# A change to a kernel

A Trainium2 kernel in Tile for eight cores. Each change is traced through the code before it is run; then its result is given, and at the end why.

## The inputs

From the reference program:

~~~python
kernel_name = 'mk_flamingo_gated_d1_seqx_r8_05314f'
~~~

The reference program's inputs, by name, type and shape, before any split over the cores:

~~~text
x: bfloat16 [8, 56, 128]
ctx_1024: bfloat16 [8, 1500, 128]
g_xattn: bfloat16 [1]
g_ffn: bfloat16 [1]
L0_xattn_w_q: bfloat16 [128, 1024]
L0_xattn_w_k: bfloat16 [128, 1024]
L0_xattn_w_v: bfloat16 [128, 1024]
L0_xattn_w_o: bfloat16 [1024, 128]
L0_ffn_router_w: bfloat16 [128, 14]
L0_ffn_rms_w: bfloat16 [14, 128]
L0_ffn_w1: bfloat16 [14, 128, 256]
L0_ffn_w2: bfloat16 [14, 256, 128]
L0_ffn_rms_w_s: bfloat16 [2, 128]
L0_ffn_w1_s: bfloat16 [2, 128, 256]
L0_ffn_w2_s: bfloat16 [2, 256, 128]
~~~

## The kernel

This version passes the check below.

~~~python
import concourse.bass as bass
import concourse.tile as tile
from concourse import mybir
F32 = mybir.dt.float32
BF16 = mybir.dt.bfloat16
ACT = mybir.ActivationFunctionType
ALU = mybir.AluOpType
AX = mybir.AxisListType
ET = mybir.EngineType
T = 56
D = 128
E_R = 14
E_S = 2
EPS_LN = 1e-5
EPS_RMS = 1.1920929e-07
EPS_GATE = 1e-9
def input_shard_spec():
    core = ("core_a", "core_b", "hbm")
    return {"x": (core, None, None), "ctx_1024": (core, None, None)}
def kernel(tc, ins, outs):
    nc = tc.nc
    with nc.allow_low_precision(reason="bf16 operands of matmuls"):
        with tc.sbuf_pool(name="sb", bufs=1) as sb, tc.psum_pool(name="ps", bufs=1) as ps:
            with tc.manual_schedule(engines={ET.PE, ET.Activation, ET.DVE, ET.SP}):
                _body(tc, nc, ins, outs[0], sb, ps)
def _body(tc, nc, ins, out, sb, ps):
    def st(shape, dt, name):
        return sb.tile(shape, dt, name=name)
    V, S, G, PE = nc.vector, nc.scalar, nc.gpsimd, nc.tensor
    x = st([T, D], BF16, "x")
    ctx = st([D, D], BF16, "ctx")
    wq = [st([D, 512], BF16, f"wq{c}") for c in range(2)]
    wk = [st([D, 512], BF16, f"wk{c}") for c in range(2)]
    wv = st([D, 1024], BF16, "wv")
    wo = st([D, 4, 2, D], BF16, "wo")
    w1 = st([D, 16, 256], BF16, "w1")
    w2 = st([D, 16, 256], BF16, "w2")
    rw = st([D, E_R], BF16, "rw")
    W1, W2 = ins["L0_ffn_w1"], ins["L0_ffn_w2"]
    W1S, W2S = ins["L0_ffn_w1_s"], ins["L0_ffn_w2_s"]
    nc.sync.dma_start(out=x[:], in_=ins["x"][0, :, :])
    nc.sync.dma_start(out=ctx[:], in_=ins["ctx_1024"][0, 0:D, :])
    for c in range(2):
        cs = slice(512 * c, 512 * c + 512)
        nc.sync.dma_start(out=wk[c][:], in_=ins["L0_xattn_w_k"][:, cs])
        nc.sync.dma_start(out=wq[c][:], in_=ins["L0_xattn_w_q"][:, cs])
    nc.sync.dma_start(out=wv[:], in_=ins["L0_xattn_w_v"][:, :])
    nc.sync.dma_start(out=wo[:], in_=ins["L0_xattn_w_o"][:, :].rearrange("(c p t) d -> p c t d", p=D, t=2))
    nc.sync.dma_start(out=rw[:], in_=ins["L0_ffn_router_w"][:, :])
    nc.sync.dma_start(out=w1[:, 0:2], in_=W1S[:, :, :].rearrange("e d f -> d e f"))
    for a in (0, 7):
        nc.sync.dma_start(out=w1[:, 2 + a:9 + a], in_=W1[a:a + 7, :, :].rearrange("e d f -> d e f"))
    nc.sync.dma_start(out=w2[:, 0:2], in_=W2S[:, :, :].rearrange("e (p c) d -> p e (c d)", c=2))
    for a in (0, 7):
        nc.sync.dma_start(out=w2[:, 2 + a:9 + a], in_=W2[a:a + 7, :, :].rearrange("e (p c) d -> p e (c d)", c=2))
    S.preload_act_table_set("natural_log_exp_and_others")
    identf = st([D, D], F32, "identf")
    mask = st([D, 2, 64], BF16, "mask")
    rmsw = st([16, D], BF16, "rmsw")
    gb = st([D, 2], BF16, "gb")
    V.memset(mask[:].rearrange("p a b -> p (a b)").bitcast(F32), 0.0)
    with tc.manual_schedule(engines={ET.Pool}):
        G.memset(identf[:], 0.0)
        G.affine_select(out=identf[:], in_=identf[:], compare_op=ALU.not_equal, fill=1.0,
                        base=0, pattern=[[-1, D]], channel_multiplier=1)
        G.affine_select(out=mask[:], in_=mask[:], compare_op=ALU.is_ge, fill=-100.0,
                        base=0, pattern=[[0, 2], [-1, 64]], channel_multiplier=1)
        G.dma_start(out=gb[:, 0:1], in_=ins["g_xattn"][:].unsqueeze(0).to_broadcast([D, 1]))
        G.dma_start(out=gb[:, 1:2], in_=ins["g_ffn"][:].unsqueeze(0).to_broadcast([D, 1]))
        G.dma_start(out=rmsw[0:2, :], in_=ins["L0_ffn_rms_w_s"][:, :])
        G.dma_start(out=rmsw[2:16, :], in_=ins["L0_ffn_rms_w"][:, :])
    warm = st([D, D], BF16, "warm")
    V.memset(warm[:].bitcast(F32), 0.0)
    def keep_warm(dst, n):
        for _ in range(n):
            PE.matmul(dst[:], warm[:], warm[:], start=True, stop=True)
    cst = st([T, 4], F32, "cst")
    e12 = EPS_LN * EPS_RMS / (1.0 + EPS_RMS)
    for j, v in enumerate((EPS_LN, e12, -0.5)):
        V.memset(cst[:, j:j + 1], v)
    eps1, eps12, mhalf = cst[:, 0:1], cst[:, 1:2], cst[:, 2:3]
    bones = st([D, 2], BF16, "bones")
    V.memset(bones[:], 0.0)
    V.memset(bones[0:64, 0:1], 1.0)
    V.memset(bones[64:128, 1:2], 1.0)
    kz = [st([D, 4, T], BF16, f"k{c}") for c in range(2)]
    vt = st([D, 4, 2, 64], BF16, "vt")
    i100 = st([D, 2, 64], BF16, "i100")
    i2 = st([D, T], BF16, "i2")
    r1 = st([D, 1], BF16, "r1")
    rb_ = st([D, 1], BF16, "r2b")
    xc = st([D, D], BF16, "xc")
    xc2 = st([D, D], BF16, "xc2")
    xct = st([D, D], BF16, "xct")
    me = st([D, E_R], BF16, "me")
    for t in (xc, r1, rb_, xc2, xct, me):
        V.memset(t[:], 0.0)
    ident = st([D, D], BF16, "ident")
    V.memset(vt[:, :, :, T:64], 0.0)
    i56f = identf[0:T, 0:T]
    i56 = ident[0:T, 0:T]
    i8 = st([D, T], BF16, "i8")
    V.tensor_scalar(i100[:], identf[:, None, 0:64].to_broadcast([D, 2, 64]), 100.0, None, ALU.mult)
    V.tensor_copy(ident[:], identf[:])
    V.tensor_scalar(i8[:], identf[:, 0:T], 0.125, None, ALU.mult)
    V.tensor_tensor(i2[:], identf[:, 0:T], identf[:, 64:64 + T], ALU.add)
    def stats(src, name):
        s6 = st([T, 6], F32, name + "6")
        mv = st([T, 2], F32, name + "mv")
        V.bn_stats(s6[:], src)
        V.bn_aggr(mv[:], s6[:])
        return mv
    def rsqrt(r, var, eps, name):
        l = st([T, 1], F32, name + "l")
        S.activation(l[:], var, ACT.Ln, bias=eps)
        S.activation(r, l[:], ACT.Exp, scale=-0.5)
    def mtile(shape, dt, name, bufs=2):
        return ps.tile(shape, dt, name=name, tag="m", bufs=bufs)
    sA = [ps.tile([D, 4, T], F32, name=f"s{c}", tag="s", bufs=2) for c in range(2)]
    sT = [ps.tile([D, 4, T], F32, name=f"st{c}", tag="t", bufs=2) for c in range(2)]
    def mask_s(c):
        PE.matmul(sA[c][:], i100[:].rearrange("p a b -> p (a b)"), mask[:, 0:1, 0:T].to_broadcast([D, 4, T]),
                  start=True, stop=False)
    def mask_t(c):
        PE.matmul(sT[c][:], mask[:].rearrange("q a k -> q (a k)"),
                  i100[:, 0:1, 0:T].to_broadcast([D, 4, T]), start=True, stop=False)
    mv1 = stats(x[:], "s1")
    V.tensor_scalar(xc[0:T], x[:], mv1[:, 0:1], None, ALU.subtract)
    fl0 = ps.tile([D, D], F32, name="fl0", tag="p", bufs=2)
    keep_warm(fl0, 9)
    mask_s(0)
    keep_warm(fl0, 4)
    ctp = mtile([D, T], F32, "ctp")
    PE.matmul(ctp[:], ctx[:], ident[:, 0:T], start=True, stop=True)
    rsqrt(r1[0:T], mv1[:, 1:2], eps1, "r1")
    ct = st([D, T], BF16, "ct")
    V.tensor_copy(ct[:], ctp[:])
    keep_warm(fl0, 3)
    xtp = mtile([D, T], F32, "xtp")
    PE.matmul(xtp[:], xc[:], ident[:, 0:T], start=True, stop=True)
    xt = st([D, T], BF16, "xt")
    V.tensor_copy(xt[:], xtp[:])
    mask_t(0)
    rbs = st([D, T], F32, "rbs")
    q = [st([D, 4, T], BF16, f"q{c}") for c in range(2)]
    def proj_k(c):
        kp = ps.tile([D, 4, T], F32, name=f"kp{c}", tag="p", bufs=2)
        for p in range(4):
            PE.matmul(kp[:, p, :], wk[c][:, p * D:(p + 1) * D], ct[:], start=True, stop=True)
        S.copy(kz[c][:], kp[:])
    def proj_q(c):
        qp = ps.tile([D, 4, T], F32, name=f"qp{c}", tag="p", bufs=2)
        for p in range(4):
            PE.matmul(qp[:, p, :], wq[c][:, p * D:(p + 1) * D], xt[:], start=True, stop=True)
        V.tensor_tensor(q[c][:], qp[:], rbs[:, None, :].to_broadcast([D, 4, T]), ALU.mult)
    lo_hi = (slice(0, 64), slice(64, 128))
    rows = (slice(0, T), slice(64, 64 + T))
    def scores(c):
        for p in range(4):
            for a in range(2):
                PE.matmul(sA[c][rows[a], p, :], q[c][lo_hi[a], p, :], kz[c][lo_hi[a], p, :],
                          start=False, stop=(p == 3))
    def scores_t(c):
        for p in range(4):
            for a in range(2):
                PE.matmul(sT[c][rows[a], p, :], kz[c][lo_hi[a], p, :], q[c][lo_hi[a], p, :],
                          start=False, stop=False)
    nm, e, pn = [None] * 2, [None] * 2, [None] * 2
    def negmax(c):
        nm[c] = st([D, 4], BF16, f"nm{c}")
        V.tensor_reduce(nm[c][:], sA[c][:], axis=AX.X, op=ALU.max, negate=True)
    def add_max(c):
        for p in range(4):
            for a in range(2):
                PE.matmul(sT[c][rows[a], p, :], nm[c][rows[a], p:p + 1].to_broadcast([T, T]), i2[rows[a], :],
                          start=False, stop=(p == 3))
    def expo(c):
        e[c] = st([D, 4, T], BF16, f"e{c}")
        S.activation(e[c][:], sT[c][:], ACT.Exp)
    def norm1(c):
        z = mtile([T, 8], F32, f"z{c}")
        for j in range(4):
            PE.matmul(z[:, 2 * j:2 * j + 2], e[c][:, j, :], bones[:], start=True, stop=True)
        r = st([T, 8], BF16, f"r{c}")
        V.reciprocal(r[:], z[:])
        return r
    def norm2(c, r):
        rb = ps.tile([D, 4, T], F32, name=f"rb{c}", tag="s", bufs=2)
        for a in range(2):
            for p in range(4):
                PE.matmul(rb[64 * a:64 * a + 64, p, :], r[:, 2 * p + a:2 * p + a + 1].to_broadcast([T, 64]), i56,
                          start=True, stop=True)
        pn[c] = st([D, 4, T], BF16, f"pn{c}")
        V.tensor_tensor(pn[c][:], e[c][:], rb[:], ALU.mult)
    proj_k(0)
    rbp = mtile([D, T], F32, "rbp")
    PE.matmul(rbp[:], r1[:].to_broadcast([D, D]), i8[:], start=True, stop=True)
    V.tensor_copy(rbs[:], rbp[:])
    flm = mtile([D, D], F32, "flm")
    keep_warm(flm, 1)
    proj_q(0)
    mask_s(1)
    keep_warm(flm, 1)
    mask_t(1)
    proj_k(1)
    proj_q(1)
    scores(0)
    negmax(0)
    scores_t(0)
    vp = ps.tile([D, 4, 2, T], F32, name="vp", tag="p", bufs=2)
    for c in range(4):
        for t in range(2):
            PE.matmul(vp[:, c, t, :], wv[:, 2 * D * c + t:2 * D * (c + 1):2], ct[:], start=True, stop=True)
    S.copy(vt[:, :, :, 0:T], vp[:])
    scores(1)
    negmax(1)
    add_max(0)
    expo(0)
    scores_t(1)
    u = [st([D, 4, D], BF16, f"u{k}") for k in range(2)]
    ups = [ps.tile([D, 4, D], F32, name=f"up{k}", tag="p", bufs=2) for k in range(2)]
    def make_u(cs):
        for c in cs:
            for t in range(2):
                for g in range(4):
                    r32 = slice(32 * g, 32 * g + 32)
                    PE.matmul(ups[g // 2][lo_hi[g % 2], c, :], vt[r32, c, t, :], wo[r32, c, t, :],
                              start=(t == 0), stop=(t == 1), tile_position=(32 * g, 64 * (g % 2)))
    make_u((0, 1))
    add_max(1)
    rr0 = norm1(0)
    expo(1)
    make_u((2, 3))
    for k in range(2):
        S.copy(u[k][:], ups[k][:])
    rr1 = norm1(1)
    norm2(0, rr0)
    norm2(1, rr1)
    rtp = mtile([D, 16], BF16, "rtp")
    PE.transpose(rtp[:], rmsw[:], ident[0:16, 0:16])
    rt = st([D, 16], BF16, "rt")
    S.copy(rt[:], rtp[:])
    rwx = st([D, 16, T], BF16, "rwx")
    G.tensor_copy(rwx[:], rt[:].unsqueeze(2).to_broadcast([D, 16, T]))
    fl3 = ps.tile([D, D], F32, name="fl3", tag="t", bufs=2)
    keep_warm(fl3, 2)
    tg = st([D, 2], F32, "tg")
    eg = st([D, 2], F32, "eg")
    S.activation(eg[:], gb[:], ACT.Exp, scale=2.0)
    V.tensor_scalar(eg[:], eg[:], 1.0, None, ALU.add)
    V.reciprocal(eg[:], eg[:])
    V.tensor_scalar(tg[:], eg[:], -2.0, 1.0, ALU.mult, ALU.add)
    o = ps.tile([T, D], F32, name="o", tag="s", bufs=2)
    for i, p in enumerate((0, 2, 1, 3, 4, 6, 5, 7)):
        PE.matmul(o[:], pn[p // 4][:, p % 4, :], u[p % 2][:, p // 2, :], start=(i == 0), stop=(i == 7))
    x2 = st([T, D], F32, "x2")
    V.scalar_tensor_tensor(x2[:], o[:], tg[0:T, 0:1], x[:], ALU.mult, ALU.add)
    fl4 = ps.tile([D, D], F32, name="fl4", tag="s", bufs=2)
    keep_warm(fl4, 16)
    mv2 = stats(x2[:], "s2")
    V.tensor_scalar(xc2[0:T], x2[:], mv2[:, 0:1], None, ALU.subtract)
    seen = st([D, 1], BF16, "seen")
    V.tensor_copy(seen[:], rwx[:, 0, 0:1])
    rsqrt(rb_[0:T], mv2[:, 1:2], eps12, "r2")
    S.preload_act_table_set("silu_and_others")
    htp = mtile([D, T], F32, "htp")
    PE.matmul(htp[:], xc2[:], ident[:, 0:T], start=True, stop=True)
    va = st([T, 1], F32, "va")
    ra_ = st([T, 1], F32, "r2a")
    G.tensor_tensor(va[:], mv2[:, 1:2], eps1, ALU.add)
    G.tensor_tensor(ra_[:], va[:], mhalf, ALU.pow)
    V.tensor_copy(xct[:, 0:T], htp[:])
    rbp2 = mtile([D, T], F32, "rbp2")
    PE.matmul(rbp2[:], rb_[:].to_broadcast([D, D]), ident[:, 0:T], start=True, stop=True)
    lp = mtile([D, E_R], F32, "lp")
    PE.matmul(lp[:], xct[:], rw[:], start=True, stop=True)
    ys = st([D, 16, T], BF16, "ys")
    ht = st([D, T], BF16, "ht")
    def scale_y(i):
        V.tensor_tensor(ys[:, 4 * i:4 * i + 4, :], ht[:, None, :].to_broadcast([D, 4, T]),
                        rwx[:, 4 * i:4 * i + 4, :], ALU.mult)
    keep_warm(fl4, 6)
    m8 = st([T, 8], F32, "m8")
    mid = st([T, 1], F32, "mid")
    dl = st([T, E_R], F32, "dl")
    sel = st([T, E_R], F32, "sel")
    uu = st([T, E_R], F32, "uu")
    th = st([T, E_R], F32, "th")
    V.tensor_tensor(ht[:], xct[:, 0:T], rbp2[:], ALU.mult)
    V.max(m8[:], lp[0:T])
    scale_y(0)
    V.tensor_scalar(mid[:], m8[:, 0:1], m8[:, 1:2], -0.5, ALU.add, ALU.mult)
    scale_y(1)
    lgm = st([T, E_R], F32, "lgm")
    V.tensor_scalar(lgm[:], lp[0:T], mid[:], ra_[:], ALU.add, ALU.mult)
    V.tensor_scalar(sel[:], lp[0:T], m8[:, 1:2], None, ALU.is_ge)
    S.activation(uu[:], lgm[:], ACT.Tanh)
    V.scalar_tensor_tensor(me[0:T], uu[:], 1.0, sel[:], ALU.add, ALU.mult)
    scale_y(2)
    V.tensor_scalar(dl[:], lp[0:T], m8[:, 0:1], ra_[:], ALU.subtract, ALU.mult)
    scale_y(3)
    hps, hs, hg = [], [], []
    def ffn1(i):
        hp = ps.tile([D, 4, 2, T], F32, name=f"hp{i}", tag="p" if i < 2 else "t", bufs=2)
        for j in range(4):
            for c in range(2):
                PE.matmul(hp[:, j, c, :], w1[:, 4 * i + j, c::2], ys[:, 4 * i + j, :], start=True, stop=True)
        hps.append(hp)
    gs3 = st([D, 4, T], BF16, "gs3")
    gbc = []
    def gates(lo, hi, tag):
        g = ps.tile([D, hi - lo, T], F32, name=f"g{lo}", tag=tag, bufs=2)
        for ex_ in range(lo, hi):
            PE.matmul(g[:, ex_ - lo, :], me[:, ex_ - 2:ex_ - 1].to_broadcast([D, D]), ident[:, 0:T],
                      start=True, stop=True)
        gbc.append(g)
    def silu(i):
        s = st([D, 4, 2, T], BF16, f"hs{i}")
        S.activation(s[:], hps[i][:], ACT.Silu)
        hs.append(s)
    ffn1(0)
    ffn1(1)
    gates(2, 8, "s")
    gates(8, 12, "s")
    ffn1(2)
    ffn1(3)
    silu(0)
    gates(12, 16, "p")
    S.activation(th[:], dl[:], ACT.Tanh, scale=0.5)
    silu(1)
    silu(2)
    S.copy(gs3[:], gbc[2][:])
    silu(3)
    osh = mtile([T, D], F32, "osh")
    for ex_ in range(2):
        for c in range(2):
            PE.matmul(osh[:], hs[0][:, ex_, c, :], w2[:, ex_, c * D:(c + 1) * D],
                      start=(ex_ + c == 0), stop=(ex_ + c == 2))
    dn = st([T, E_R], F32, "dn")
    ex = st([T, E_R], F32, "ex")
    junk = st([T, E_R], F32, "junk")
    zz = st([T, 2], F32, "zz")
    rd = st([T, 1], F32, "rd")
    rn = st([T, 1], F32, "rn")
    xs = st([T, D], F32, "xs")
    def gate(i):
        lo = 2 if i == 0 else 0
        g = st([D, 4, 2, T], BF16, f"hg{i}")
        gsrc = (gbc[0][:, 0:2, :], gbc[0][:, 2:6, :], gbc[1][:], gs3[:])[i]
        V.tensor_tensor(g[:, lo:], hs[i][:, lo:],
                        gsrc.unsqueeze(2).to_broadcast([D, 4 - lo, 2, T]), ALU.mult)
        hg.append(g)
    V.tensor_scalar(dn[:], th[:], -1.0, 1.0, ALU.mult, ALU.add)
    gate(0)
    V.reciprocal(dn[:], dn[:])
    gate(1)
    V.scalar_tensor_tensor(ex[:], th[:], 1.0, dn[:], ALU.add, ALU.mult, accum_out=zz[:, 0:1])
    gate(2)
    V.scalar_tensor_tensor(junk[:], ex[:], 1.0, sel[:], ALU.mult, ALU.mult, accum_out=zz[:, 1:2])
    gate(3)
    V.tensor_scalar(rd[:], zz[:, 0:1], EPS_GATE, zz[:, 1:2], ALU.mult, ALU.add)
    V.tensor_scalar(rn[:], zz[:, 1:2], tg[0:T, 1:2], 0.5, ALU.mult, ALU.mult)
    V.reciprocal(rd[:], rd[:])
    V.scalar_tensor_tensor(xs[:], osh[:], tg[0:T, 1:2], x2[:], ALU.mult, ALU.add)
    V.tensor_scalar(rd[:], rd[:], rn[:], None, ALU.mult)
    oro = mtile([T, D], F32, "oro")
    for ex_ in range(2, 16):
        for c in range(2):
            PE.matmul(oro[:], hg[ex_ // 4][:, ex_ % 4, c, :], w2[:, ex_, c * D:(c + 1) * D],
                      start=(ex_ == 2 and c == 0), stop=(ex_ == 15 and c == 1))
    mine = st([T, D], BF16, "mine")
    V.scalar_tensor_tensor(mine[:], oro[:], rd[:], xs[:], ALU.mult, ALU.add)
    every = st([T // 2, 8, 2, D], BF16, "every")
    with tc.collective(replica_groups=[list(range(8))], shared_outs=[every[:]], sems=1) as cc:
        (recv,) = cc.sems
        inc = 0
        for c in range(2):
            inc += cc.remote_dma_broadcast_einops(every[:, :, c, :], mine[c::2, :], remote_sem=recv,
                                                  repeat="R p f -> S p R f")
        cc.wait_inc(recv, inc, acquire=[every[:]])
    nc.sync.dma_start(out=out[:, :, :].rearrange("r (p c) f -> p r (c f)", c=2),
                      in_=every[:].rearrange("p r c f -> p r (c f)"))
~~~

## The check

Each version is built for the chip and then run in the instruction-level simulator with its race detector on. The run must end, and the outputs must be finite and agree with the reference within bounds. A version can fail by a data race, a semaphore race, a deadlock, NaN or inf, wrong values, a read of memory that it has not written, or a refusal by the build. The simulator fills memory that was never written with NaN and refuses most reads of bytes that still belong to an earlier tile. Tile gives a tile its slot at its first write; tiles of one tag take their slots in the order in which the code first writes them, while other ready work may be reordered; a deadlock over slots is found when the kernel is built.

## Change 1, to the kernel above

~~~diff
--- before.py
+++ after.py
@@ -58,6 +58,8 @@
     mask = st([D, 2, 64], BF16, "mask")
     rmsw = st([16, D], BF16, "rmsw")
     gb = st([D, 2], BF16, "gb")
+    xd = st([D, D], BF16, "xd")
+    hs = [st([D, 4, 2, 64], BF16, f"hs{i}") for i in range(4)]
     V.memset(mask[:].rearrange("p a b -> p (a b)").bitcast(F32), 0.0)
     with tc.manual_schedule(engines={ET.Pool}):
         G.memset(identf[:], 0.0)
@@ -69,12 +71,17 @@
         G.dma_start(out=gb[:, 1:2], in_=ins["g_ffn"][:].unsqueeze(0).to_broadcast([D, 1]))
         G.dma_start(out=rmsw[0:2, :], in_=ins["L0_ffn_rms_w_s"][:, :])
         G.dma_start(out=rmsw[2:16, :], in_=ins["L0_ffn_rms_w"][:, :])
+        G.memset(xd[:], 0.0)
+        for a in (0, 64):
+            G.dma_start(out=xd[a:a + T, :], in_=ins["x"][0, :, :])
+        for t in hs:
+            G.memset(t[:, :, :, T:64], 0.0)
     warm = st([D, D], BF16, "warm")
     V.memset(warm[:].bitcast(F32), 0.0)
     def keep_warm(dst, n):
         for _ in range(n):
             PE.matmul(dst[:], warm[:], warm[:], start=True, stop=True)
-    cst = st([T, 4], F32, "cst")
+    cst = st([D, 4], F32, "cst")
     e12 = EPS_LN * EPS_RMS / (1.0 + EPS_RMS)
     for j, v in enumerate((EPS_LN, e12, -0.5)):
         V.memset(cst[:, j:j + 1], v)
@@ -91,10 +98,13 @@
     rb_ = st([D, 1], BF16, "r2b")
     xc = st([D, D], BF16, "xc")
     xc2 = st([D, D], BF16, "xc2")
-    xct = st([D, D], BF16, "xct")
-    me = st([D, E_R], BF16, "me")
-    for t in (xc, r1, rb_, xc2, xct, me):
+    xcp = st([D, 192], BF16, "xcp")
+    xct = xcp[:, 64:64 + T]
+    pn = [st([D, 4, 64], BF16, f"pn{c}") for c in range(2)]
+    for t in (xc, r1, rb_, xc2, xcp):
         V.memset(t[:], 0.0)
+    for t in pn:
+        V.memset(t[:, :, T:64], 0.0)
     ident = st([D, D], BF16, "ident")
     V.memset(vt[:, :, :, T:64], 0.0)
     i56f = identf[0:T, 0:T]
@@ -105,8 +115,9 @@
     V.tensor_scalar(i8[:], identf[:, 0:T], 0.125, None, ALU.mult)
     V.tensor_tensor(i2[:], identf[:, 0:T], identf[:, 64:64 + T], ALU.add)
     def stats(src, name):
-        s6 = st([T, 6], F32, name + "6")
-        mv = st([T, 2], F32, name + "mv")
+        n = src.shape[0]
+        s6 = st([n, 6], F32, name + "6")
+        mv = st([n, 2], F32, name + "mv")
         V.bn_stats(s6[:], src)
         V.bn_aggr(mv[:], s6[:])
         return mv
@@ -132,7 +143,7 @@
     keep_warm(fl0, 4)
     ctp = mtile([D, T], F32, "ctp")
     PE.matmul(ctp[:], ctx[:], ident[:, 0:T], start=True, stop=True)
-    rsqrt(r1[0:T], mv1[:, 1:2], eps1, "r1")
+    rsqrt(r1[0:T], mv1[:, 1:2], eps1[0:T], "r1")
     ct = st([D, T], BF16, "ct")
     V.tensor_copy(ct[:], ctp[:])
     keep_warm(fl0, 3)
@@ -165,7 +176,7 @@
             for a in range(2):
                 PE.matmul(sT[c][rows[a], p, :], kz[c][lo_hi[a], p, :], q[c][lo_hi[a], p, :],
                           start=False, stop=False)
-    nm, e, pn = [None] * 2, [None] * 2, [None] * 2
+    nm, e = [None] * 2, [None] * 2
     def negmax(c):
         nm[c] = st([D, 4], BF16, f"nm{c}")
         V.tensor_reduce(nm[c][:], sA[c][:], axis=AX.X, op=ALU.max, negate=True)
@@ -190,8 +201,7 @@
             for p in range(4):
                 PE.matmul(rb[64 * a:64 * a + 64, p, :], r[:, 2 * p + a:2 * p + a + 1].to_broadcast([T, 64]), i56,
                           start=True, stop=True)
-        pn[c] = st([D, 4, T], BF16, f"pn{c}")
-        V.tensor_tensor(pn[c][:], e[c][:], rb[:], ALU.mult)
+        V.tensor_tensor(pn[c][:, :, 0:T], e[c][:], rb[:], ALU.mult)
     proj_k(0)
     rbp = mtile([D, T], F32, "rbp")
     PE.matmul(rbp[:], r1[:].to_broadcast([D, D]), i8[:], start=True, stop=True)
@@ -250,126 +260,131 @@
     V.tensor_scalar(eg[:], eg[:], 1.0, None, ALU.add)
     V.reciprocal(eg[:], eg[:])
     V.tensor_scalar(tg[:], eg[:], -2.0, 1.0, ALU.mult, ALU.add)
-    o = ps.tile([T, D], F32, name="o", tag="s", bufs=2)
+    o = ps.tile([D, D], F32, name="o", tag="s", bufs=2)
     for i, p in enumerate((0, 2, 1, 3, 4, 6, 5, 7)):
-        PE.matmul(o[:], pn[p // 4][:, p % 4, :], u[p % 2][:, p // 2, :], start=(i == 0), stop=(i == 7))
-    x2 = st([T, D], F32, "x2")
-    V.scalar_tensor_tensor(x2[:], o[:], tg[0:T, 0:1], x[:], ALU.mult, ALU.add)
+        PE.matmul(o[:], pn[p // 4][:, p % 4:p % 4 + 1, :].to_broadcast([D, 2, 64]), u[p % 2][:, p // 2, :],
+                  start=(i == 0), stop=(i == 7))
+    x2 = st([D, D], F32, "x2")
+    rws = st([D, 7, 2], BF16, "rws")
+    for j in range(2):
+        V.tensor_copy(rws[:, :, 1 - j], rw[:].rearrange("p (a b) -> p a b", b=2)[:, :, j])
+    V.scalar_tensor_tensor(x2[:], o[:], tg[:, 0:1], xd[:], ALU.mult, ALU.add)
     fl4 = ps.tile([D, D], F32, name="fl4", tag="s", bufs=2)
     keep_warm(fl4, 16)
     mv2 = stats(x2[:], "s2")
-    V.tensor_scalar(xc2[0:T], x2[:], mv2[:, 0:1], None, ALU.subtract)
+    V.tensor_scalar(xc2[0:T], x2[0:T], mv2[0:T, 0:1], None, ALU.subtract)
     seen = st([D, 1], BF16, "seen")
     V.tensor_copy(seen[:], rwx[:, 0, 0:1])
-    rsqrt(rb_[0:T], mv2[:, 1:2], eps12, "r2")
+    rsqrt(rb_[0:T], mv2[0:T, 1:2], eps12[0:T], "r2")
     S.preload_act_table_set("silu_and_others")
     htp = mtile([D, T], F32, "htp")
     PE.matmul(htp[:], xc2[:], ident[:, 0:T], start=True, stop=True)
-    va = st([T, 1], F32, "va")
-    ra_ = st([T, 1], F32, "r2a")
+    va = st([D, 1], F32, "va")
+    ra_ = st([D, 1], F32, "r2a")
     G.tensor_tensor(va[:], mv2[:, 1:2], eps1, ALU.add)
     G.tensor_tensor(ra_[:], va[:], mhalf, ALU.pow)
-    V.tensor_copy(xct[:, 0:T], htp[:])
+    V.tensor_copy(xct, htp[:])
     rbp2 = mtile([D, T], F32, "rbp2")
     PE.matmul(rbp2[:], rb_[:].to_broadcast([D, D]), ident[:, 0:T], start=True, stop=True)
     lp = mtile([D, E_R], F32, "lp")
-    PE.matmul(lp[:], xct[:], rw[:], start=True, stop=True)
+    PE.matmul(lp[:], xcp[:, 64:192], rw[:], start=True, stop=False)
+    PE.matmul(lp[:], xcp[:, 0:128], rws[:].rearrange("p a b -> p (a b)"), start=False, stop=True)
     ys = st([D, 16, T], BF16, "ys")
     ht = st([D, T], BF16, "ht")
     def scale_y(i):
         V.tensor_tensor(ys[:, 4 * i:4 * i + 4, :], ht[:, None, :].to_broadcast([D, 4, T]),
                         rwx[:, 4 * i:4 * i + 4, :], ALU.mult)
     keep_warm(fl4, 6)
-    m8 = st([T, 8], F32, "m8")
-    mid = st([T, 1], F32, "mid")
-    dl = st([T, E_R], F32, "dl")
-    sel = st([T, E_R], F32, "sel")
-    uu = st([T, E_R], F32, "uu")
-    th = st([T, E_R], F32, "th")
-    V.tensor_tensor(ht[:], xct[:, 0:T], rbp2[:], ALU.mult)
-    V.max(m8[:], lp[0:T])
-    scale_y(0)
-    V.tensor_scalar(mid[:], m8[:, 0:1], m8[:, 1:2], -0.5, ALU.add, ALU.mult)
-    scale_y(1)
-    lgm = st([T, E_R], F32, "lgm")
-    V.tensor_scalar(lgm[:], lp[0:T], mid[:], ra_[:], ALU.add, ALU.mult)
-    V.tensor_scalar(sel[:], lp[0:T], m8[:, 1:2], None, ALU.is_ge)
-    S.activation(uu[:], lgm[:], ACT.Tanh)
-    V.scalar_tensor_tensor(me[0:T], uu[:], 1.0, sel[:], ALU.add, ALU.mult)
-    scale_y(2)
-    V.tensor_scalar(dl[:], lp[0:T], m8[:, 0:1], ra_[:], ALU.subtract, ALU.mult)
-    scale_y(3)
-    hps, hs, hg = [], [], []
+    m8 = st([D, 8], F32, "m8")
+    mid = st([D, 1], F32, "mid")
+    dl = st([D, E_R], F32, "dl")
+    sel = st([D, E_R], F32, "sel")
+    uu = st([D, E_R], F32, "uu")
+    th = st([D, E_R], F32, "th")
+    me = st([D, E_R], F32, "me")
+    lgm = st([D, E_R], F32, "lgm")
+    dn = st([D, E_R], F32, "dn")
+    ex = st([D, E_R], F32, "ex")
+    junk = st([D, E_R], F32, "junk")
+    zz = st([D, 2], F32, "zz")
+    rd = st([D, 1], F32, "rd")
+    rn = st([D, 1], F32, "rn")
+    xs = st([T, D], F32, "xs")
+    hps = []
     def ffn1(i):
         hp = ps.tile([D, 4, 2, T], F32, name=f"hp{i}", tag="p" if i < 2 else "t", bufs=2)
         for j in range(4):
             for c in range(2):
                 PE.matmul(hp[:, j, c, :], w1[:, 4 * i + j, c::2], ys[:, 4 * i + j, :], start=True, stop=True)
         hps.append(hp)
-    gs3 = st([D, 4, T], BF16, "gs3")
-    gbc = []
-    def gates(lo, hi, tag):
-        g = ps.tile([D, hi - lo, T], F32, name=f"g{lo}", tag=tag, bufs=2)
-        for ex_ in range(lo, hi):
-            PE.matmul(g[:, ex_ - lo, :], me[:, ex_ - 2:ex_ - 1].to_broadcast([D, D]), ident[:, 0:T],
-                      start=True, stop=True)
-        gbc.append(g)
     def silu(i):
-        s = st([D, 4, 2, T], BF16, f"hs{i}")
-        S.activation(s[:], hps[i][:], ACT.Silu)
-        hs.append(s)
-    ffn1(0)
-    ffn1(1)
-    gates(2, 8, "s")
-    gates(8, 12, "s")
-    ffn1(2)
-    ffn1(3)
+        S.activation(hs[i][:, :, :, 0:T], hps[i][:], ACT.Silu)
+    def slot(dst, k):
+        for c in range(2):
+            for a in range(2):
+                ex_ = 2 * k + a
+                PE.matmul(dst[lo_hi[a], :], hs[ex_ // 4][:, ex_ % 4, c, :], w2[:, ex_, c * D:(c + 1) * D],
+                          start=(c == 0), stop=(c == 1))
+    oro = mtile([T, D], F32, "oro")
+    def add_slot(src, k):
+        PE.matmul(oro[:], i2[:], src, start=(k == 1), stop=(k == 7))
+    pr = [st([D, 2, D], BF16, f"pr{i}") for i in range(4)]
+    V.tensor_tensor(ht[:], xct, rbp2[:], ALU.mult)
+    scale_y(0)
+    V.max(m8[:], lp[:])
+    scale_y(1)
+    V.tensor_scalar(mid[:], m8[:, 0:1], m8[:, 1:2], -0.5, ALU.add, ALU.mult)
+    scale_y(2)
+    V.tensor_scalar(lgm[:], lp[:], mid[:], ra_[:], ALU.add, ALU.mult)
+    scale_y(3)
+    V.tensor_scalar(sel[:], lp[:], m8[:, 1:2], None, ALU.is_ge)
+    V.tensor_scalar(dl[:], lp[:], m8[:, 0:1], ra_[:], ALU.subtract, ALU.mult)
+    for i in range(4):
+        ffn1(i)
     silu(0)
-    gates(12, 16, "p")
+    S.activation(uu[:], lgm[:], ACT.Tanh)
+    silu(1)
     S.activation(th[:], dl[:], ACT.Tanh, scale=0.5)
-    silu(1)
     silu(2)
-    S.copy(gs3[:], gbc[2][:])
     silu(3)
-    osh = mtile([T, D], F32, "osh")
+    V.scalar_tensor_tensor(me[:], uu[:], 1.0, sel[:], ALU.add, ALU.mult)
+    y = [ps.tile([D, 2, D], F32, name=f"y{i}", tag="s" if i < 2 else "p", bufs=2) for i in range(4)]
+    ylast = ps.tile([D, D], F32, name="ylast", tag="t", bufs=2)
+    slot(y[0][:, 0, :], 1)
     for ex_ in range(2):
         for c in range(2):
-            PE.matmul(osh[:], hs[0][:, ex_, c, :], w2[:, ex_, c * D:(c + 1) * D],
+            PE.matmul(y[0][0:64, 1, :], hs[0][:, ex_, c, :], w2[:, ex_, c * D:(c + 1) * D],
                       start=(ex_ + c == 0), stop=(ex_ + c == 2))
-    dn = st([T, E_R], F32, "dn")
-    ex = st([T, E_R], F32, "ex")
-    junk = st([T, E_R], F32, "junk")
-    zz = st([T, 2], F32, "zz")
-    rd = st([T, 1], F32, "rd")
-    rn = st([T, 1], F32, "rn")
-    xs = st([T, D], F32, "xs")
-    def gate(i):
-        lo = 2 if i == 0 else 0
-        g = st([D, 4, 2, T], BF16, f"hg{i}")
-        gsrc = (gbc[0][:, 0:2, :], gbc[0][:, 2:6, :], gbc[1][:], gs3[:])[i]
-        V.tensor_tensor(g[:, lo:], hs[i][:, lo:],
-                        gsrc.unsqueeze(2).to_broadcast([D, 4 - lo, 2, T]), ALU.mult)
-        hg.append(g)
+    def gate(dst, src, k, n):
+        V.tensor_tensor(dst, src, me[:, 2 * k - 2:2 * (k + n - 1) - 1:2].unsqueeze(2).to_broadcast([D, n, D]), ALU.mult)
+    for i in (1, 2):
+        for a in range(2):
+            slot(y[i][:, a, :], 2 * i + a)
+        if i == 1:
+            add_slot(pr[0][:, 0, :], 1)
+        else:
+            for a in range(2):
+                add_slot(pr[1][:, a, :], 2 + a)
+    slot(y[3][:, 0, :], 6)
+    slot(ylast[:], 7)
+    for k in range(4, 8):
+        add_slot(pr[k // 2][:, k % 2, :], k)
+    gate(pr[0][:, 0:1, :], y[0][:, 0:1, :], 1, 1)
     V.tensor_scalar(dn[:], th[:], -1.0, 1.0, ALU.mult, ALU.add)
-    gate(0)
+    V.scalar_tensor_tensor(xs[:], y[0][0:T, 1, :], tg[0:T, 1:2], x2[0:T], ALU.mult, ALU.add)
     V.reciprocal(dn[:], dn[:])
-    gate(1)
+    gate(pr[1][:], y[1][:], 2, 2)
     V.scalar_tensor_tensor(ex[:], th[:], 1.0, dn[:], ALU.add, ALU.mult, accum_out=zz[:, 0:1])
-    gate(2)
+    gate(pr[2][:], y[2][:], 4, 2)
     V.scalar_tensor_tensor(junk[:], ex[:], 1.0, sel[:], ALU.mult, ALU.mult, accum_out=zz[:, 1:2])
-    gate(3)
+    gate(pr[3][:, 0:1, :], y[3][:, 0:1, :], 6, 1)
+    S.activation(pr[3][:, 1, :], ylast[:], ACT.Copy, scale=me[:, 12:13])
     V.tensor_scalar(rd[:], zz[:, 0:1], EPS_GATE, zz[:, 1:2], ALU.mult, ALU.add)
-    V.tensor_scalar(rn[:], zz[:, 1:2], tg[0:T, 1:2], 0.5, ALU.mult, ALU.mult)
+    V.tensor_scalar(rn[:], zz[:, 1:2], tg[:, 1:2], 0.5, ALU.mult, ALU.mult)
     V.reciprocal(rd[:], rd[:])
-    V.scalar_tensor_tensor(xs[:], osh[:], tg[0:T, 1:2], x2[:], ALU.mult, ALU.add)
     V.tensor_scalar(rd[:], rd[:], rn[:], None, ALU.mult)
-    oro = mtile([T, D], F32, "oro")
-    for ex_ in range(2, 16):
-        for c in range(2):
-            PE.matmul(oro[:], hg[ex_ // 4][:, ex_ % 4, c, :], w2[:, ex_, c * D:(c + 1) * D],
-                      start=(ex_ == 2 and c == 0), stop=(ex_ == 15 and c == 1))
     mine = st([T, D], BF16, "mine")
-    V.scalar_tensor_tensor(mine[:], oro[:], rd[:], xs[:], ALU.mult, ALU.add)
+    V.scalar_tensor_tensor(mine[:], oro[:], rd[0:T], xs[:], ALU.mult, ALU.add)
     every = st([T // 2, 8, 2, D], BF16, "every")
     with tc.collective(replica_groups=[list(range(8))], shared_outs=[every[:]], sems=1) as cc:
         (recv,) = cc.sems
~~~

### Trace

1. Hunks in diff order.
   - `xd` [128,128] BF16 is added, with `hs[0..3]` [128,4,2,64]. Pool zeroes `xd`, DMAs x to partitions 0:56 and 64:120, and zeroes columns 56:64 of `hs`.
   - `cst` grows to 128 partitions.
   - `xct`/`me` become `xcp` [128,192] with the view `xct = xcp[:, 64:120]`. `pn` is allocated early at width 64 with a zeroed tail.
   - `stats` takes n partitions, and `eps1` is sliced.
   - `pn` is written at 0:T.
   - `o` and `x2` get 128 rows, and `rws` holds pair-swapped router columns.
   - `lp` takes two matmuls.
   - The router works on 128 rows, the gate-broadcast matmuls go, and expert pairs go to PSUM tiles `y[0..3]` and `ylast` (tags s, s, p, p, t).
   - `gate` scales y into `pr[0..3]`, and `add_slot` folds the halves into `oro` (tag m) through `i2`.

2. Is every byte of `xd` written before use? `G.memset(xd[:], 0.0)` covers it, and the two DMAs follow in traced order, so Tile orders the overlapping writes. Rows 56:64 and 120:128 stay 0. Closed by the memset.

3. Duplication in `o`: the stationary operand is `pn[...][:, p, :]` broadcast [128,2,64], so M = 128 and rows 64+t repeat row t. Tail columns are zeroed by `V.memset(t[:, :, T:64], 0.0)` and columns 0:56 are written in `norm2`. Every row of `o` is finite, with rows 56:64 at 0. `tg` has 128 rows because `gb` is broadcast over D. `x2` is therefore finite on all 128 rows; a zero row has variance 0, and `va` = 1e-5 under the pow is finite.

4. Logits: the first matmul uses `xcp[:, 64:192]`. Its output row m is column 64+m, so rows 0:56 carry tokens and rows 56:128 read zeroed columns. The second uses `xcp[:, 0:128]`, so output rows 64:120 carry tokens. The first has start=True over all four quadrants and the second has start=False, so it adds. Rows 64:120 get `rws`, whose column 2a+1-j holds router column 2a+j; column 0 there is expert 1. All of `xcp` is zeroed first, and both `rws` parities are written. The arithmetic closes.

5. `slot(dst, k)`: for k=1 the experts are 2 and 3. `hs[0][:, 2, c, :]` goes to partitions 0:64 and `hs[0][:, 3, c, :]` to 64:128. The order is c=0 a=0, c=0 a=1, c=1 a=0, c=1 a=1. Two groups are open in one bank, but in quadrants 0-1 and 2-3; the Trainium skill's PSUM page has the clear act per bank × quadrants written, so neither start clears the other's bits. The next slot in the same bank (`y[i][:, 1, :]`) starts after the previous one's sum is complete, and a clear leaves data intact. The last trip, k=7, uses experts 14 and 15: `hs[3][:, 2..3]`, w2 indices 14 and 15, in range. `y[0][64:128, 1, :]` is never written, but the reader is `y[0][0:T, 1, :]`. Closed.

6. Gate columns: `me[:, 2*k-2:2*(k+n-1)-1:2]` for k=1, n=1 is 0:1:2, one column. For k=2, n=2 it is 2:5:2, columns 2 and 4. For k=6, n=1 it is 10:11:2, one column. `ylast` uses `me[:, 12:13]`. The upper half holds the swapped partner, so row 64+t of column 2 is routed expert 3. Indices agree with step 4.

7. PSUM slots. Tag s: `o`, `fl4`, `y0`, `y1`; `fl4` has no reader beyond its own writes, and `o` is read by `x2`. Tag p: `hp0`, `hp1`, `y2`, `y3`, and the silus that read hp are traced earlier. Tag t: `hp2`, `hp3`, `ylast`, likewise. Tag m: `htp`, `rbp2`, `lp`, `oro`; `oro` takes `rbp2`'s slot, which `ht` releases. Each tile is at most one 2 KiB bank. No slot cycle appears.

8. Who writes `pr` before `add_slot` reads it? `pr = [st([D, 2, D], BF16, f"pr{i}") for i in range(4)]` only names tiles; no memset of `pr` occurs. The code writes instructions in this order:
   - `slot(y[0][:, 0, :], 1)` and the two shared experts.
   - Loop i=1: slots 2 and 3, then `add_slot(pr[0][:, 0, :], 1)`.
   - Loop i=2: slots 4 and 5, then `add_slot(pr[1][:, a, :], 2 + a)` for a = 0, 1.
   - Slots 6 and 7, then `add_slot` for k=4..7, reading `pr[2]` and `pr[3]`.
   - Only after that `gate(pr[0][:, 0:1, :], y[0][:, 0:1, :], 1, 1)`, then the gates to `pr[1]`, `pr[2]`, `pr[3][:, 0:1, :]` and the ACT copy to `pr[3][:, 1, :]`.

9. Could these be deferred closures, with the PE lines merely placed early while the data dependency still points from gate to add? `add_slot` calls `PE.matmul(oro[:], i2[:], src, ...)` at once, and `gate` calls `V.tensor_tensor` at once. Tile derives RAW, WAR and WAW from the access history as each instruction is traced. When the first `add_slot` is traced, `pr[0]` has no writer, so no RAW edge to the later gate exists. The later gate gets a WAR edge instead: DVE must wait until PE has read. That order is the reverse of what the sum needs.

10. Could per-engine manual ordering rescue it? It fixes the order on PE and on DVE, but the cross-engine edge is still the traced one. PE needs only `i2` and a free `oro` slot before it executes `add_slot(…, 1)`, while gate 0 is behind that read. All seven `add_slot` calls read `pr` bytes whose only writers come later in the text.

11. Is it a deadlock instead? Traced edges run y slots → gate and add → gate, with nothing from gate back to PE's adds, so no cycle follows from dependencies. `pr` has no slot at the time of the read, since Tile gives a slot at first write. The read therefore falls on a tile that holds nothing: the builder objects to it, or the simulator sees never-written bytes (NaN fill) on PE. Either way, the first event is a read of unwritten memory.

12. Remaining places. `y[0][0:T, 1, :]` is read by `xs` after being written. `ex`, `zz`, `rd` and `rn` are in write-then-read order. `me` is written before the gates and before the ACT scale read. `uu` and `th` are written on ACT before DVE reads them. `S.activation(..., ACT.Copy, scale=me[:, 12:13])` has a [P,1] fp32 scale in SBUF, a form the Trainium skill's ScalarE page allows. `hs` tails are zeroed on Pool before PE reads width 64.

13. Weighing: the routing algebra, banks and slots hold. The `pr` reads precede every `pr` write in the traced order, on every schedule. The forecast is a failure by a read of memory never written, met at `add_slot(pr[0][:, 0, :], 1)`. A NaN report or a build refusal are the lesser ways the same fault could be named.

Verdict before the run: it reads memory that it has not written, or goes out of bounds (chance of passing: 3 in 100).

### Result

The version was refused by the build.

~~~text
AssertionError: matmul: the stationary operand (lhsT) lowers to [[256, 128], [0, 2], [1, 64]], which must be a [K, M] pattern with exactly one free dimension (got 3 dims including the partition dim); slice or rearrange lhsT so its free dims merge (the compiler back end: "RHS AP can only have one free dimension")
~~~

## Trying a fix

The build refuses a matmul whose `lhsT` lowers to `[[256, 128], [0, 2], [1, 64]]`. `pn[c]` is [128, 4, 64], a row of 256 elements. `pn[p // 4][:, p % 4:p % 4 + 1, :].to_broadcast([D, 2, 64])` gives that pattern: 128 partitions, a zero-stride dimension of 2 and 64 columns. Step 3 took it as M = 128, but the two free dimensions cannot merge. The repair can fill both halves of `o` from [128, 64] operands; two matmuls into rows 0:64 and 64:128, as `slot` does, leave `pn` alone. The other printed stationary operands have one free dimension. Steps 8 to 11 name a second fault that this refusal hid: every `add_slot` precedes its `pr` writers. Each gate and the `ACT.Copy` must precede its adds while following its slots.

~~~diff
--- before.py
+++ after.py
@@ -263,6 +263,7 @@
     o = ps.tile([D, D], F32, name="o", tag="s", bufs=2)
     for i, p in enumerate((0, 2, 1, 3, 4, 6, 5, 7)):
-        PE.matmul(o[:], pn[p // 4][:, p % 4:p % 4 + 1, :].to_broadcast([D, 2, 64]), u[p % 2][:, p // 2, :],
-                  start=(i == 0), stop=(i == 7))
+        for a in range(2):
+            PE.matmul(o[lo_hi[a], :], pn[p // 4][:, p % 4, :], u[p % 2][:, p // 2, :],
+                      start=(i == 0), stop=(i == 7))
     x2 = st([D, D], F32, "x2")
     rws = st([D, 7, 2], BF16, "rws")
@@ -358,26 +359,25 @@
     def gate(dst, src, k, n):
         V.tensor_tensor(dst, src, me[:, 2 * k - 2:2 * (k + n - 1) - 1:2].unsqueeze(2).to_broadcast([D, n, D]), ALU.mult)
-    for i in (1, 2):
-        for a in range(2):
-            slot(y[i][:, a, :], 2 * i + a)
-        if i == 1:
-            add_slot(pr[0][:, 0, :], 1)
-        else:
-            for a in range(2):
-                add_slot(pr[1][:, a, :], 2 + a)
-    slot(y[3][:, 0, :], 6)
-    slot(ylast[:], 7)
-    for k in range(4, 8):
-        add_slot(pr[k // 2][:, k % 2, :], k)
     gate(pr[0][:, 0:1, :], y[0][:, 0:1, :], 1, 1)
     V.tensor_scalar(dn[:], th[:], -1.0, 1.0, ALU.mult, ALU.add)
     V.scalar_tensor_tensor(xs[:], y[0][0:T, 1, :], tg[0:T, 1:2], x2[0:T], ALU.mult, ALU.add)
     V.reciprocal(dn[:], dn[:])
+    for a in range(2):
+        slot(y[1][:, a, :], 2 + a)
+    add_slot(pr[0][:, 0, :], 1)
     gate(pr[1][:], y[1][:], 2, 2)
     V.scalar_tensor_tensor(ex[:], th[:], 1.0, dn[:], ALU.add, ALU.mult, accum_out=zz[:, 0:1])
+    for a in range(2):
+        slot(y[2][:, a, :], 4 + a)
+    for a in range(2):
+        add_slot(pr[1][:, a, :], 2 + a)
     gate(pr[2][:], y[2][:], 4, 2)
     V.scalar_tensor_tensor(junk[:], ex[:], 1.0, sel[:], ALU.mult, ALU.mult, accum_out=zz[:, 1:2])
+    slot(y[3][:, 0, :], 6)
+    slot(ylast[:], 7)
     gate(pr[3][:, 0:1, :], y[3][:, 0:1, :], 6, 1)
     S.activation(pr[3][:, 1, :], ylast[:], ACT.Copy, scale=me[:, 12:13])
+    for k in range(4, 8):
+        add_slot(pr[k // 2][:, k % 2, :], k)
     V.tensor_scalar(rd[:], zz[:, 0:1], EPS_GATE, zz[:, 1:2], ALU.mult, ALU.add)
     V.tensor_scalar(rn[:], zz[:, 1:2], tg[:, 1:2], 0.5, ALU.mult, ALU.mult)
~~~

Both `o` groups have a [128, 64] stationary operand and use separate quadrants, so their starts do not clear each other's bits. Each `pr` part is now written before its add, while the order on TensorE and VectorE stays that of the change. The tile order y0, y1, y2, y3, `ylast` also stays, and all eight PSUM banks still suffice. The remaining risks are the bf16 rounding of `pr` against the bounds and an operand form not yet reached by the build. Chance of passing: 82 in 100.

The patched version passed the check.

The run confirms that the patched version builds and that its outputs agree with the reference; it was not run on a chip. The patch cures both faults, although no run tested the reordered `gate` and `add_slot` lines alone. It gives up the single 128-row matmul for each `pn` slice: eight matmuls into `o` become sixteen. The queue order of the expert part on TensorE and VectorE is kept, and no further place needs mending.

## Why change 1 failed

The rule is that a stationary operand must be a [K, M] pattern with exactly one free dimension; the message states it and ties it to the compiler back end. Before the change, `pn[p // 4][:, p % 4, :]` was one unbroken run, which kept it.

The second rule is Tile's: in straight code, Tile by itself draws an edge from writer to reader only if the writer is traced first. An `add_slot` traced ahead of its `gate` or `S.activation` therefore waits for no value. The first run stopped before those lines, and the passing run has them already in order, so no run shows how that fault alone would be reported.

On a chip. The build refuses this version, so no program exists and nothing reaches a chip.

The trace in hindsight. Step 3 went wrong. It took "the stationary operand is `pn[...][:, p, :]` broadcast [128,2,64], so M = 128" as legal and checked only values; it never lowered the pattern to step and count pairs. The kernel's other stationary broadcasts, such as `r1[:].to_broadcast([D, D])`, keep one free dimension; `mask[:, 0:1, 0:T].to_broadcast([D, 4, T])` keeps more, but as the moving operand.

Steps 8 to 10 describe a real ordering fault, and the patched version does not have it. Step 11's "the first event is a read of unwritten memory" and step 13's forecast fail because the operand refusal comes at an earlier call.

Step 1 also misreads the diff where it says that `xct`/`me` become `xcp`. Only `xct` becomes a view of `xcp`; `me` stays a tile of its own, now F32, whose 128 rows are all written by the `V.scalar_tensor_tensor` on `me[:]`.

To carry over. When a change slices, rearranges or broadcasts a matmul's stationary operand, write out its step and count pairs and see whether the free dimensions merge into one. A zero-step repeat over a run of 64 does not.
